# Attention output multiplied by a SiLU feed-forward branch, plus the residual

A Trainium2 kernel in raw Bass for eight cores, and a series of changes to it. Each change is traced through the code, then its result is given.

Each core handles two sequences of 2048 rows in 128-row blocks: rows are normalised, transposed on the tensor engine through `PS` and split into bf16 high and low parts, from which Q, K, V and the low-rank projection are built. In the main loop `scores` fills the four banks of `PS`, the scalar engine takes the exponential into `A_sb` and copies it to `Ah`, and the vector engine forms `Al`. SP's transposing DMAs move `Ah` and `Al` into the double-buffered `ATh` and `ATl`, which `av` consumes one block behind the scores; `wo` projects its result two blocks behind them. The feed-forward product in `W[0]` and `W[1]` gates the projected attention output in `G`, and GpSimd adds the residual held in `xio` before SP stores it. All five engines are ordered only by explicit semaphores whose counts run on across both sequences.

## The inputs

The reference program's inputs, by name, type and shape, before any split over the cores:

~~~text
L0_attn_x: float32 [16, 2048, 1024]
L0_attn_head_dim_mask: int32 [128]
L0_attn_w_q: float32 [1024, 128]
L0_attn_w_k: float32 [1024, 128]
L0_attn_w_v: float32 [1024, 128]
L0_attn_w_o: float32 [128, 1024]
L0_ffn_kernel: float32 [1024, 1024]
L0_ffn_bias: float32 [1024]
L0_ffn_a: float32 [1024, 16]
L0_ffn_b: float32 [16, 1024]
~~~

## The kernel

This version passes the check below.

~~~python
import contextlib
import numpy as np
import concourse.bass as bass
import concourse.mybir as mybir
from concourse.bass_utils import run_bass_kernel_spmd
F32 = mybir.dt.float32
BF16 = mybir.dt.bfloat16
I32 = mybir.dt.int32
Alu = mybir.AluOpType
Act = mybir.ActivationFunctionType
AX = mybir.AxisListType
NCORES = 8
SEQ_PER_CORE = 2
S = 2048
D = 1024
NTB = S // 128
NG = S // 512
NKC = D // 128
VA = 144
C_ATT = float(np.float32(1.0) / np.sqrt(np.float32(128.0)))
LN_EPS = 1e-5
ROUND = 12582912.0
def build_nc():
    nc = bass.Bass("TRN2", target_bir_lowering=False)
    x_hbm = nc.dram_tensor("x", [SEQ_PER_CORE * S, D], F32, kind="ExternalInput")
    mask_hbm = nc.dram_tensor("mask", [128, 1], I32, kind="ExternalInput")
    wq_hbm = nc.dram_tensor("wq", [D, 128], F32, kind="ExternalInput")
    wk_hbm = nc.dram_tensor("wk", [D, 128], F32, kind="ExternalInput")
    wv_hbm = nc.dram_tensor("wv", [D, 128], F32, kind="ExternalInput")
    wo_hbm = nc.dram_tensor("wo", [128, D], F32, kind="ExternalInput")
    kern_hbm = nc.dram_tensor("kern", [D, D], F32, kind="ExternalInput")
    bias_hbm = nc.dram_tensor("fbias", [1, D], F32, kind="ExternalInput")
    a_hbm = nc.dram_tensor("la", [D, 16], F32, kind="ExternalInput")
    b_hbm = nc.dram_tensor("lb", [16, D], F32, kind="ExternalInput")
    y_hbm = nc.dram_tensor("y", [SEQ_PER_CORE * S, D], F32, kind="ExternalOutput")
    ctx = contextlib.ExitStack()
    def sb(name, shape, dtype):
        return ctx.enter_context(nc.sbuf_tensor(name, shape, dtype))
    def sem(name):
        return ctx.enter_context(nc.semaphore(name))
    identf = sb("identf", [128, 128], F32)
    identb = sb("identb", [128, 128], BF16)
    wq_h = sb("wq_h", [128, D], BF16); wq_l = sb("wq_l", [128, D], BF16)
    wk_h = sb("wk_h", [128, D], BF16); wk_l = sb("wk_l", [128, D], BF16)
    va_h = sb("va_h", [128, NKC * VA], BF16); va_l = sb("va_l", [128, NKC * VA], BF16)
    wo_h = sb("wo_h", [128, D], BF16); wo_l = sb("wo_l", [128, D], BF16)
    q_sb = sb("q_sb", [128, NKC * D], BF16)
    bst = sb("bst", [128, D], BF16)
    maskr = sb("maskr", [128, 1], I32)
    maskf = sb("maskf", [128, 1], F32)
    epsb = sb("epsb", [128, 1], F32)
    km = sb("km", [128, NKC], F32)
    kmaxc = sb("kmaxc", [128, 1], F32)
    ksc = sb("ksc", [1, 4], F32)
    invsc = sb("invsc", [128, 3], F32)
    bnst = sb("bnst", [128, 8 * 12], F32)
    mv = sb("mv", [128, 2 * NTB * 2], F32)
    lnv = sb("lnv", [128, 4], F32)
    rstd = sb("rstd", [128, 2 * NTB], F32)
    nm2 = sb("nm2", [128, 4], F32)
    nmax = sb("nmax", [128, 2], F32)
    asum2 = sb("asum2", [128, 4], F32)
    asum = sb("asum", [128, 2], F32)
    arec = sb("arec", [128, 2], F32)
    rs = sb("rs", [128, 2 * NTB], F32)
    xin = [sb(f"xin{i}", [128, D], F32) for i in range(4)]
    xn = [sb(f"xn{i}", [128, D], F32) for i in range(2)]
    xTh = sb("xTh", [128, NKC * S], BF16); xTl = sb("xTl", [128, NKC * S], BF16)
    Qh = sb("Qh", [128, S], BF16); Ql = sb("Ql", [128, S], BF16)
    Kh = sb("Kh", [128, S], BF16); Kl = sb("Kl", [128, S], BF16)
    Vh = sb("Vh", [128, S], BF16); Vl = sb("Vl", [128, S], BF16)
    xat = [sb(f"xat{i}", [128, 512], BF16) for i in range(2)]
    xstk = sb("xstk", [128, S], BF16)
    hTh = sb("hTh", [128, 128], BF16); hTl = sb("hTl", [128, 128], BF16)
    G = [sb(f"G{i}", [128, D], F32) for i in range(2)]
    tanh_sb = sb("tanh_sb", [128, D], F32)
    xio = [sb(f"xio{i}", [128, D], F32) for i in range(2)]
    arena = sb("arena", [128, NKC * D], F32)
    arena_at = nc.lookup_mloc(arena).addr
    A_sb = nc.alloc_sbuf_tensor_at("A_sb", [128, S], F32, offset=arena_at)
    Ah = nc.alloc_sbuf_tensor_at("Ah", [128, S], BF16, offset=arena_at + 8192)
    Al = nc.alloc_sbuf_tensor_at("Al", [128, S], BF16, offset=arena_at + 12288)
    ATh = [nc.alloc_sbuf_tensor_at(f"ATh{i}", [128, S], BF16, offset=arena_at + 16384 + 4096 * i)
           for i in range(2)]
    ATl = [nc.alloc_sbuf_tensor_at(f"ATl{i}", [128, S], BF16, offset=arena_at + 24576 + 4096 * i)
           for i in range(2)]
    wst = G
    a_st = nc.alloc_sbuf_tensor_at("a_st", [128, 128], F32, offset=nc.lookup_mloc(xio[0]).addr)
    iof = nc.alloc_sbuf_tensor_at("iof", [128, 128], I32, offset=nc.lookup_mloc(xio[0]).addr + 512)
    iop = nc.alloc_sbuf_tensor_at("iop", [128, 128], I32, offset=nc.lookup_mloc(xio[0]).addr + 1024)
    krow = nc.alloc_sbuf_tensor_at("krow", [1, 128], F32, offset=nc.lookup_mloc(xio[0]).addr + 1536)
    onesr = nc.alloc_sbuf_tensor_at("onesr", [1, 128], F32, offset=nc.lookup_mloc(xio[0]).addr + 2048)
    b_st = tanh_sb
    PS = ctx.enter_context(nc.psum_tensor("PS", [128, 2048], F32))
    W = [ctx.enter_context(nc.psum_tensor(f"W{i}", [128, 512], F32)) for i in range(4)]
    ld_x = [sem(f"ld_x{i}") for i in range(4)]
    ld_res = [sem(f"ld_res{i}") for i in range(2)]
    st_y = [sem(f"st_y{i}") for i in range(2)]
    ld_w = [sem(f"ld_w{i}") for i in range(2)]
    ld_wv, ld_wo = sem("ld_wv"), sem("ld_wo")
    ld_k = [sem(f"ld_k{i}") for i in range(4)]
    ld_a, ld_mask, ld_b = sem("ld_a"), sem("ld_mask"), sem("ld_b")
    t_a = [sem(f"t_a{i}") for i in range(2)]
    p_tx = sem("p_tx")
    p_q, p_k, p_va, p_xt = sem("p_q"), sem("p_k"), sem("p_va"), sem("p_xt")
    p_kt, p_kb = sem("p_kt"), sem("p_kb")
    p_s = sem("p_s")
    p_f = sem("p_f")
    p_av, p_wo = sem("p_av"), sem("p_wo")
    v_id, v_ones, v_eps, v_mask, v_wom = (
        sem("v_id"), sem("v_ones"), sem("v_eps"), sem("v_mask"), sem("v_wom"))
    v_amax, v_kmax, v_krow, v_kM, v_krec, v_inv, v_sc, v_is = (
        sem("v_amax"), sem("v_kmax"), sem("v_krow"), sem("v_kM"), sem("v_krec"), sem("v_inv"),
        sem("v_sc"), sem("v_is"))
    v_kr, v_kq, v_bh, v_bst = sem("v_kr"), sem("v_kq"), sem("v_bh"), sem("v_bst")
    v_bn, v_mv, v_xn, v_xl = sem("v_bn"), sem("v_mv"), sem("v_xn"), sem("v_xl")
    v_ql, v_kl, v_vl, v_xal, v_xt = (
        sem("v_ql"), sem("v_kl"), sem("v_vl"), sem("v_xal"), sem("v_xt"))
    v_mx, v_nm, v_al, v_as, v_rc, v_rs = (
        sem("v_mx"), sem("v_nm"), sem("v_al"), sem("v_as"), sem("v_rc"), sem("v_rs"))
    v_g, v_hl, v_w = sem("v_g"), sem("v_hl"), sem("v_w")
    a_ln, a_rstd, a_xh = sem("a_ln"), sem("a_rstd"), sem("a_xh")
    a_qh, a_kh, a_vh, a_xah = sem("a_qh"), sem("a_kh"), sem("a_vh"), sem("a_xah")
    a_exp, a_ah, a_th, a_hh = sem("a_exp"), sem("a_ah"), sem("a_th"), sem("a_hh")
    g_iota, g_set, g_whi, g_wlo, g_ahi, g_alo, g_out = (
        sem("g_iota"), sem("g_set"), sem("g_whi"), sem("g_wlo"), sem("g_ahi"), sem("g_alo"),
        sem("g_out"))
    def xT_of(t, b):
        q = b % NTB
        return t.rearrange("p (c t) -> p c t", t=S)[:, :, q * 128:(q + 1) * 128]
    def xT_chunk(t, c, b):
        q = b % NTB
        return t[:, c * S + q * 128:c * S + (q + 1) * 128]
    def chunks(t):
        return t.rearrange("p (c t) -> p c t", t=128)
    def va_of(psum):
        return psum[:, 0:2 * VA].rearrange("p (i n) -> p i n", i=2)
    def sync_program(e):
        def x_load(b):
            if b >= 4:
                e.wait_ge(v_xn, b - 3)
            e.dma_start(xin[b % 4][:, :], x_hbm[b * 128:(b + 1) * 128, :]).then_inc(ld_x[b % 4], 16)
        def res_load(b):
            if b == 0:
                e.wait_ge(g_alo, 1)
                e.wait_ge(v_id, 2)
                e.wait_ge(v_kM, 1)
                e.wait_ge(p_kb, 1)
            if b >= 2:
                e.wait_ge(st_y[b % 2], 16 * (b // 2))
            e.dma_start(xio[b % 2][:, :], x_hbm[b * 128:(b + 1) * 128, :]).then_inc(ld_res[b % 2], 16)
        def a_transposes(b):
            for h in range(2):
                hs = slice(h * 1024, (h + 1) * 1024)
                e.wait_ge(v_al, 2 * b + h + 1)
                if b >= 2:
                    e.wait_ge(p_av, b - 1)
                e.dma_start_transpose(chunks(ATh[b % 2][:, hs]), Ah[:, hs]).then_inc(t_a[h], 16)
                e.dma_start_transpose(chunks(ATl[b % 2][:, hs]), Al[:, hs]).then_inc(t_a[h], 16)
        def y_store(b):
            e.wait_ge(g_out, b + 1)
            e.dma_start(y_hbm[b * 128:(b + 1) * 128, :], xio[b % 2][:, :]).then_inc(st_y[b % 2], 16)
        for b in range(NTB):
            x_load(b)
        for s in range(SEQ_PER_CORE):
            b0 = s * NTB
            if s == 0:
                for b in range(NTB, NTB + 4):
                    x_load(b)
            else:
                for b in range(b0 + 4, b0 + NTB):
                    x_load(b)
            for b in range(b0, b0 + NTB):
                if b >= b0 + 2:
                    y_store(b - 2)
                a_transposes(b)
                res_load(b)
            y_store(b0 + NTB - 2)
            y_store(b0 + NTB - 1)
        for i in range(2):
            e.wait_ge(st_y[i], 16 * NTB)
    def tensor_program(e):
        def x_transposes(b):
            e.wait_ge(v_xn, b + 1)
            h = b % 2
            if b == NTB or b == NTB + 1:
                e.wait_ge(a_exp, 2 * (NTB - 1) + h + 1)
            elif b >= 2:
                e.wait_ge(v_xl, b - 1)
            for c in range(NKC):
                mm = e.matmul(PS[:, h * 1024 + c * 128:h * 1024 + (c + 1) * 128],
                              xn[h][:, c * 128:(c + 1) * 128], identf[:, :],
                              start=c % 4 == 0, stop=c % 4 == 3, is_transpose=True)
            mm.then_inc(p_tx, 1)
        def proj(g, w_h, w_l, ps, done):
            gc = (g % NG) * 512
            for c in range(NKC):
                e.matmul(ps[:, :], w_h[:, c * 128:(c + 1) * 128],
                         xTh[:, c * S + gc:c * S + gc + 512], start=c == 0, stop=False)
                e.matmul(ps[:, :], w_l[:, c * 128:(c + 1) * 128],
                         xTh[:, c * S + gc:c * S + gc + 512], start=False, stop=False)
                mm = e.matmul(ps[:, :], w_h[:, c * 128:(c + 1) * 128],
                              xTl[:, c * S + gc:c * S + gc + 512], start=False, stop=c == NKC - 1)
            mm.then_inc(done, 1)
        def v_and_xa(g, i):
            ps = W[2 + i]
            for j in range(2):
                b = g * 4 + 2 * i + j
                out = ps[:, j * VA:(j + 1) * VA]
                for c in range(NKC):
                    hi, lo = va_h[:, c * VA:(c + 1) * VA], va_l[:, c * VA:(c + 1) * VA]
                    e.matmul(out, xT_chunk(xTh, c, b), hi, start=c == 0, stop=False)
                    e.matmul(out, xT_chunk(xTh, c, b), lo, start=False, stop=False)
                    mm = e.matmul(out, xT_chunk(xTl, c, b), hi, start=False, stop=c == NKC - 1)
            mm.then_inc(p_va, 1)
        def xa_transposes(g):
            e.wait_ge(v_xal, 2 * g + 2)
            e.wait_ge(v_kl, g + 1)
            if g == 0:
                e.wait_ge(g_set, 7)
            ps = W[1][:, 0:256].bitcast(BF16)
            for i in range(4):
                mm = e.matmul(ps[:, i * 128:(i + 1) * 128], xat[g % 2][:, i * 128:(i + 1) * 128],
                              identb[:, :], start=True, stop=True, is_transpose=True)
            mm.then_inc(p_xt, 1)
        def scores(b):
            q = b % NTB
            qs = slice(q * 128, (q + 1) * 128)
            for j in range(4):
                ks = slice(j * 512, (j + 1) * 512)
                if q == 0:
                    if j == 0:
                        e.wait_ge(v_ql, (b // NTB + 1) * NG)
                        e.wait_ge(v_kl, (b // NTB + 1) * NG)
                    e.wait_ge(v_xl, b + 15 + j // 2)
                else:
                    e.wait_ge(a_exp, 2 * (b - 1) + j // 2 + 1)
                e.matmul(PS[:, ks], Qh[:, qs], Kh[:, ks], start=True, stop=False)
                e.matmul(PS[:, ks], Qh[:, qs], Kl[:, ks], start=False, stop=False)
                mm = e.matmul(PS[:, ks], Ql[:, qs], Kh[:, ks], start=False, stop=True)
                if j % 2 == 1:
                    mm.then_inc(p_s, 1)
        def ffn(b, h):
            q = b % NTB
            if b == 0 and h == 0:
                e.wait_ge(v_kq, NKC)
                e.wait_ge(v_bst, 1)
            if q == 0 and h == 0:
                e.wait_ge(v_xt, (b // NTB + 1) * NG)
            if q > 0:
                e.wait_ge(v_g, 2 * (b - 1) + h + 1)
            ps = W[h][:, :]
            for c in range(NKC):
                mv_ = q_sb[:, c * D + h * 512:c * D + (h + 1) * 512]
                e.matmul(ps, xT_chunk(xTh, c, b), mv_, start=c == 0, stop=False)
                e.matmul(ps, xT_chunk(xTl, c, b), mv_, start=False, stop=False)
            e.matmul(ps, xstk[:, q * 128:(q + 1) * 128], bst[:, h * 512:(h + 1) * 512],
                     start=False, stop=True).then_inc(p_f, 1)
        def av(b):
            if b % NTB == 0:
                e.wait_ge(v_vl, (b // NTB + 1) * 8)
                e.wait_ge(v_xal, (b // NTB + 1) * 8)
            else:
                e.wait_ge(v_w, 2 * b)
                e.wait_ge(v_hl, b)
            out = W[3][:, 0:128]
            for k in range(16):
                ks = slice(k * 128, (k + 1) * 128)
                if k % 8 == 0:
                    e.wait_ge(t_a[k // 8], 32 * (b + 1))
                e.matmul(out, Vh[:, ks], ATh[b % 2][:, ks], start=k == 0, stop=False)
                e.matmul(out, Vl[:, ks], ATh[b % 2][:, ks], start=False, stop=False)
                mm = e.matmul(out, Vh[:, ks], ATl[b % 2][:, ks], start=False, stop=k == 15)
            mm.then_inc(p_av, 1)
        def wo(b):
            for h in range(2):
                hs = slice(h * 512, (h + 1) * 512)
                if h == 0:
                    e.wait_ge(v_hl, b + 1)
                    if b == 0:
                        e.wait_ge(g_wlo, 4)
                    if b % NTB > 0:
                        e.wait_ge(v_w, 2 * (b - 1) + 1)
                ps = W[2 + h][:, :]
                e.matmul(ps, hTh[:, :], wo_h[:, hs], start=True, stop=False)
                e.matmul(ps, hTh[:, :], wo_l[:, hs], start=False, stop=False)
                e.matmul(ps, hTl[:, :], wo_h[:, hs], start=False, stop=True).then_inc(p_wo, 1)
        e.wait_ge(v_id, 2)
        for b in range(4):
            x_transposes(b)
        for s in range(SEQ_PER_CORE):
            for it in range(NG):
                g = s * NG + it
                nb = (g + 1) * 4 if it + 1 < NG else None
                e.wait_ge(a_xh, g * 4 + 4)
                e.wait_ge(v_xl, g * 4 + 4)
                if g == 0:
                    e.wait_ge(g_wlo, 1)
                elif it > 0:
                    e.wait_ge(v_ql, g)
                else:
                    e.wait_ge(v_g, 2 * (s * NTB - 1) + 1)
                proj(g, wq_h, wq_l, W[0], p_q)
                if nb:
                    x_transposes(nb)
                if it > 0:
                    xa_transposes(g - 1)
                if g == 0:
                    e.wait_ge(g_wlo, 3)
                    e.wait_ge(g_alo, 1)
                elif it > 0:
                    e.wait_ge(v_vl, 2 * g - 1)
                    e.wait_ge(v_xal, 2 * g - 1)
                else:
                    e.wait_ge(v_w, 2 * (s * NTB - 1) + 1)
                v_and_xa(g, 0)
                if nb:
                    x_transposes(nb + 1)
                if s == 0 and it == 1:
                    e.wait_ge(v_kmax, 1)
                    e.wait_ge(v_xt, 1)
                    e.matmul(W[1][0:1, 0:128], kmaxc[:, :], identf[:, :], start=True, stop=True,
                             is_transpose=True).then_inc(p_kt, 1)
                if s == 0 and it == 2:
                    e.wait_ge(v_sc, 1)
                    e.wait_ge(v_ones, 1)
                    e.wait_ge(v_xt, 2)
                    e.matmul(W[1][:, 0:3], onesr[0:1, :], ksc[0:1, 0:3], start=True,
                             stop=True).then_inc(p_kb, 1)
                if it > 0:
                    e.wait_ge(v_vl, 2 * g)
                    e.wait_ge(v_xal, 2 * g)
                elif s > 0:
                    e.wait_ge(v_w, 2 * s * NTB)
                v_and_xa(g, 1)
                if nb:
                    x_transposes(nb + 2)
                if g == 0:
                    e.wait_ge(g_wlo, 2)
                elif it == 0:
                    e.wait_ge(v_g, 2 * s * NTB)
                else:
                    e.wait_ge(v_xt, g)
                if s == 0 and it == 1:
                    e.wait_ge(v_krow, 1)
                if s == 0 and it == 2:
                    e.wait_ge(v_is, 1)
                proj(g, wk_h, wk_l, W[1], p_k)
                if nb:
                    x_transposes(nb + 3)
            xa_transposes(s * NG + NG - 1)
            b0 = s * NTB
            for b in range(b0, b0 + NTB):
                scores(b)
                if b >= b0 + 2:
                    wo(b - 2)
                ffn(b, 0)
                ffn(b, 1)
                if b > b0:
                    av(b - 1)
            if s == 0:
                x_transposes(NTB)
                x_transposes(NTB + 1)
            wo(b0 + NTB - 2)
            av(b0 + NTB - 1)
            wo(b0 + NTB - 1)
            if s == 0:
                x_transposes(NTB + 2)
                x_transposes(NTB + 3)
    def vector_program(e):
        def stats(b):
            e.wait_ge(ld_x[b % 4], 16 * (b // 4 + 1))
            r = b % 8 * 12
            if b >= 8:
                e.wait_ge(v_mv, b - 7)
            for h in range(2):
                e.bn_stats(bnst[:, r + h * 6:r + (h + 1) * 6],
                           xin[b % 4][:, h * 512:(h + 1) * 512]).then_inc(v_bn, 1)
            e.wait_ge(v_bn, 2 * b + 2)
            e.bn_aggr(mv[:, 2 * b:2 * b + 2], bnst[:, r:r + 12]).then_inc(v_mv, 1)
        def normalize(b):
            e.wait_ge(a_rstd, b // 4 + 1)
            if b >= 2:
                e.wait_ge(p_tx, b - 1)
            e.tensor_scalar(xn[b % 2][:, :], xin[b % 4][:, :], mv[:, 2 * b:2 * b + 1],
                            rstd[:, b:b + 1], Alu.subtract, Alu.mult).then_inc(v_xn, 1)
        def x_low(b):
            h = b % 2
            e.wait_ge(a_xh, b + 1)
            e.tensor_tensor(xT_of(xTl, b), chunks(PS[:, h * 1024:(h + 1) * 1024]), xT_of(xTh, b),
                            Alu.subtract).then_inc(v_xl, 1)
        def va_low(g, i):
            n = 2 * g + i + 1
            tb = (g % NG) * 4 + 2 * i
            src = va_of(W[2 + i])
            e.wait_ge(a_vh, n)
            e.wait_ge(a_xah, n)
            e.tensor_tensor(Vl[:, tb * 128:(tb + 2) * 128].rearrange("p (i n) -> p i n", i=2),
                            src[:, :, 0:128],
                            Vh[:, tb * 128:(tb + 2) * 128].rearrange("p (i n) -> p i n", i=2),
                            Alu.subtract).then_inc(v_vl, 1)
            xv = xat[g % 2][:, i * 256:(i + 1) * 256].rearrange("p (i n) -> p i n", i=2)
            e.tensor_tensor(xv[:, :, 16:32], src[:, :, 128:144], xv[:, :, 0:16],
                            Alu.subtract).then_inc(v_xal, 1)
        def xa_copy(g):
            gc = (g % NG) * 512
            e.wait_ge(p_xt, g + 1)
            e.tensor_copy(xstk[:, gc:gc + 512], W[1][:, 0:256].bitcast(BF16)).then_inc(v_xt, 1)
        def kernel_max(i):
            e.wait_ge(ld_k[i], 16)
            e.tensor_reduce(km[:, 2 * i:2 * i + 2],
                            arena[:, i * 2048:(i + 1) * 2048].rearrange("p (c n) -> p c n", c=2),
                            AX.X, Alu.max, apply_absolute_value=True).then_inc(v_amax, 1)
        def kernel_chunk(c):
            ch = arena[:, c * D:(c + 1) * D]
            e.tensor_scalar(ch, ch, invsc[:, 0:1], ROUND, Alu.mult, Alu.add).then_inc(v_kr, 1)
            e.wait_ge(v_kr, c + 1)
            e.tensor_scalar(q_sb[:, c * D:(c + 1) * D], ch, ROUND, None,
                            Alu.subtract).then_inc(v_kq, 1)
        def stacked_b():
            e.wait_ge(ld_b, 16 * 5)
            e.tensor_scalar(bst[:, :], b_st[:, :], invsc[:, 0:1], None, Alu.mult).then_inc(v_bh, 1)
            e.wait_ge(v_bh, 1)
            e.scalar_tensor_tensor(bst[32:64, :], b_st[32:64, :], invsc[32:64, 0:1], bst[32:64, :],
                                   Alu.mult, Alu.subtract)
            e.scalar_tensor_tensor(bst[96:128, :], b_st[96:128, :], invsc[96:128, 0:1],
                                   bst[96:128, :], Alu.mult, Alu.subtract).then_inc(v_bst, 1)
        def w_half(b, h):
            e.wait_ge(p_wo, 2 * b + h + 1)
            hs = slice(h * 512, (h + 1) * 512)
            if h == 0:
                e.wait_ge(v_rs, b + 1)
                e.wait_ge(v_g, 2 * b + 2)
            e.scalar_tensor_tensor(G[b % 2][:, hs], W[2 + h][:, :], rs[:, b:b + 1],
                                   G[b % 2][:, hs], Alu.mult, Alu.mult).then_inc(v_w, 1)
        def gate(b, h):
            hs = slice(h * 512, (h + 1) * 512)
            e.wait_ge(a_th, 2 * b + h + 1)
            if h == 0 and b >= 2:
                e.wait_ge(g_out, b - 1)
            if b < 2 and h == 0:
                e.wait_ge(g_wlo, 4)
            e.scalar_tensor_tensor(G[b % 2][:, hs], tanh_sb[:, hs], 1.0, W[h][:, :], Alu.add,
                                   Alu.mult).then_inc(v_g, 1)
        def h_low(b):
            e.wait_ge(a_hh, b + 1)
            e.tensor_tensor(hTl[:, :], W[3][:, 0:128], hTh[:, :], Alu.subtract).then_inc(v_hl, 1)
        e.wait_ge(g_iota, 1)
        e.tensor_tensor(identf[:, :], iof[:, :], iop[:, :], Alu.is_equal).then_inc(v_id, 1)
        e.tensor_tensor(identb[:, :], iof[:, :], iop[:, :], Alu.is_equal).then_inc(v_id, 1)
        e.memset(onesr[:, :], 1.0).then_inc(v_ones, 1)
        e.memset(epsb[:, :], LN_EPS).then_inc(v_eps, 1)
        for b in range(4):
            stats(b)
        e.wait_ge(ld_mask, 16)
        e.tensor_copy(maskf[:, :], maskr[:, :]).then_inc(v_mask, 1)
        normalize(0)
        normalize(1)
        for s in range(SEQ_PER_CORE):
            b0 = s * NTB
            x_low(b0)
            normalize(b0 + 2)
            x_low(b0 + 1)
            normalize(b0 + 3)
            x_low(b0 + 2)
            x_low(b0 + 3)
            for b in range(b0 + 4, b0 + 8):
                stats(b)
            if s == 0:
                e.wait_ge(ld_wo, 16)
                e.wait_ge(v_mask, 1)
                e.tensor_scalar(wst[1][:, :], wst[1][:, :], maskf[:, 0:1], None,
                                Alu.mult).then_inc(v_wom, 1)
            for it in range(NG):
                g = s * NG + it
                qcols = slice(it * 512, (it + 1) * 512)
                nb = (g + 1) * 4 if it + 1 < NG else None
                if nb:
                    normalize(nb)
                    normalize(nb + 1)
                e.wait_ge(a_qh, g + 1)
                e.scalar_tensor_tensor(Ql[:, qcols], W[0][:, :], C_ATT, Qh[:, qcols], Alu.mult,
                                       Alu.subtract).then_inc(v_ql, 1)
                if nb:
                    x_low(nb)
                    normalize(nb + 2)
                if it > 0:
                    xa_copy(g - 1)
                if s == 0 and it == 1:
                    for i in range(4):
                        kernel_max(i)
                    e.wait_ge(v_amax, 4)
                    e.tensor_reduce(kmaxc[:, :], km[:, :], AX.X, Alu.max).then_inc(v_kmax, 1)
                va_low(g, 0)
                if nb:
                    x_low(nb + 1)
                    normalize(nb + 3)
                if s == 0 and it == 1:
                    e.wait_ge(p_kt, 1)
                    e.tensor_copy(krow[:, :], W[1][0:1, 0:128]).then_inc(v_krow, 1)
                    e.wait_ge(v_krow, 1)
                    e.tensor_reduce(ksc[0:1, 3:4], krow[:, :], AX.X, Alu.max).then_inc(v_kM, 1)
                    e.wait_ge(v_kM, 1)
                    e.reciprocal(ksc[0:1, 3:4], ksc[0:1, 3:4]).then_inc(v_krec, 1)
                    e.wait_ge(v_krec, 1)
                    e.tensor_scalar(ksc[0:1, 0:1], ksc[0:1, 3:4], 7.0, None,
                                    Alu.mult).then_inc(v_inv, 1)
                    e.wait_ge(v_inv, 1)
                    e.reciprocal(ksc[0:1, 1:2], ksc[0:1, 0:1]).then_inc(v_inv, 1)
                    e.wait_ge(v_inv, 2)
                    e.tensor_scalar(ksc[0:1, 2:3], ksc[0:1, 1:2], 0.5, None,
                                    Alu.mult).then_inc(v_sc, 1)
                if s == 0 and it == 2:
                    e.wait_ge(p_kb, 1)
                    e.tensor_copy(invsc[:, :], W[1][:, 0:3]).then_inc(v_is, 1)
                va_low(g, 1)
                if nb:
                    x_low(nb + 2)
                e.wait_ge(a_kh, g + 1)
                e.tensor_tensor(Kl[:, qcols], W[1][:, :], Kh[:, qcols],
                                Alu.subtract).then_inc(v_kl, 1)
                if nb:
                    x_low(nb + 3)
                if it + 2 < NG:
                    for b in range((g + 2) * 4, (g + 2) * 4 + 4):
                        stats(b)
                if s == 0 and it == 2:
                    e.wait_ge(v_is, 1)
                    stacked_b()
                    for c in range(4):
                        kernel_chunk(c)
                if s == 0 and it == 3:
                    for c in range(4, 8):
                        kernel_chunk(c)
            xa_copy(s * NG + NG - 1)
            for b in range(b0, b0 + NTB):
                i = b % 2
                for h in range(2):
                    e.wait_ge(p_s, 2 * b + h + 1)
                    e.tensor_reduce(nm2[:, 2 * i + h:2 * i + h + 1], PS[:, h * 1024:(h + 1) * 1024],
                                    AX.X, Alu.max).then_inc(v_mx, 1)
                e.wait_ge(v_mx, 2 * b + 2)
                e.tensor_reduce(nmax[:, i:i + 1], nm2[:, 2 * i:2 * i + 2], AX.X, Alu.max,
                                negate=True).then_inc(v_nm, 1)
                if b >= b0 + 2:
                    w_half(b - 2, 0)
                    w_half(b - 2, 1)
                for h in range(2):
                    hs = slice(h * 1024, (h + 1) * 1024)
                    e.wait_ge(a_ah, 2 * b + h + 1)
                    if b >= 1:
                        e.wait_ge(t_a[h], 32 * b)
                    e.tensor_tensor(Al[:, hs], A_sb[:, hs], Ah[:, hs],
                                    Alu.subtract).then_inc(v_al, 1)
                gate(b, 0)
                e.tensor_tensor(asum[:, i:i + 1], asum2[:, 2 * i:2 * i + 1],
                                asum2[:, 2 * i + 1:2 * i + 2], Alu.add).then_inc(v_as, 1)
                e.wait_ge(v_as, b + 1)
                e.reciprocal(arec[:, i:i + 1], asum[:, i:i + 1]).then_inc(v_rc, 1)
                e.wait_ge(v_rc, b + 1)
                e.tensor_scalar(rs[:, b:b + 1], arec[:, i:i + 1], invsc[:, 2:3], None,
                                Alu.mult).then_inc(v_rs, 1)
                gate(b, 1)
                if b > b0:
                    h_low(b - 1)
                if s == 0 and b == NTB - 3:
                    for n in range(NTB, NTB + 4):
                        stats(n)
            if s == 0:
                normalize(NTB)
                normalize(NTB + 1)
            w_half(b0 + NTB - 2, 0)
            w_half(b0 + NTB - 2, 1)
            h_low(b0 + NTB - 1)
            w_half(b0 + NTB - 1, 0)
            w_half(b0 + NTB - 1, 1)
    def scalar_program(e):
        def inv_std(g):
            e.wait_ge(v_mv, 4 * g + 4)
            if g == 0:
                e.wait_ge(v_eps, 1)
            if g > 0:
                e.wait_ge(a_rstd, g)
            var = mv[:, 8 * g:8 * g + 8].rearrange("p (b n) -> p b n", n=2)[:, :, 1]
            e.activation(lnv[:, :], var, Act.Ln, bias=epsb[:, 0:1], scale=1.0).then_inc(a_ln, 1)
            e.wait_ge(a_ln, g + 1)
            e.activation(rstd[:, 4 * g:4 * g + 4], lnv[:, :], Act.Exp, bias=0.0,
                         scale=-0.5).then_inc(a_rstd, 1)
        def x_high(b):
            h = b % 2
            e.wait_ge(p_tx, b + 1)
            e.copy(xT_of(xTh, b), chunks(PS[:, h * 1024:(h + 1) * 1024])).then_inc(a_xh, 1)
        def h_high(b):
            e.wait_ge(p_av, b + 1)
            if b >= 1:
                e.wait_ge(p_wo, 2 * b)
            e.copy(hTh[:, :], W[3][:, 0:128]).then_inc(a_hh, 1)
        def va_high(g, i):
            tb = (g % NG) * 4 + 2 * i
            src = va_of(W[2 + i])
            e.wait_ge(p_va, 2 * g + i + 1)
            e.copy(Vh[:, tb * 128:(tb + 2) * 128].rearrange("p (i n) -> p i n", i=2),
                   src[:, :, 0:128]).then_inc(a_vh, 1)
            if g >= 2:
                e.wait_ge(p_xt, g - 1)
            elif g == 0 and i == 0:
                e.wait_ge(g_set, 3)
            xv = xat[g % 2][:, i * 256:(i + 1) * 256].rearrange("p (i n) -> p i n", i=2)
            e.copy(xv[:, :, 0:16], src[:, :, 128:144])
            e.copy(xv[:, :, 32:48], src[:, :, 128:144]).then_inc(a_xah, 1)
        e.dma_start(wst[0].rearrange("p (c n) -> p c n", c=NKC),
                    wq_hbm.rearrange("(c p) n -> p c n", p=128)).then_inc(ld_w[0], 16)
        e.dma_start(wst[1].rearrange("p (c n) -> p c n", c=NKC),
                    wk_hbm.rearrange("(c p) n -> p c n", p=128)).then_inc(ld_w[1], 16)
        e.dma_start(a_st.rearrange("p (c r) -> p c r", c=NKC),
                    a_hbm.rearrange("(c p) r -> p c r", p=128)).then_inc(ld_a, 16)
        e.dma_start(maskr[:, :], mask_hbm[:, :]).then_inc(ld_mask, 16)
        inv_std(0)
        for s in range(SEQ_PER_CORE):
            b0 = s * NTB
            for b in range(b0, b0 + 4):
                x_high(b)
            inv_std(s * NG + 1)
            for it in range(NG):
                g = s * NG + it
                qcols = slice(it * 512, (it + 1) * 512)
                nb = (g + 1) * 4 if it + 1 < NG else None
                e.wait_ge(p_q, g + 1)
                e.activation(Qh[:, qcols], W[0][:, :], Act.Copy, bias=0.0,
                             scale=C_ATT).then_inc(a_qh, 1)
                if nb:
                    x_high(nb)
                va_high(g, 0)
                if nb:
                    x_high(nb + 1)
                va_high(g, 1)
                if nb:
                    x_high(nb + 2)
                e.wait_ge(p_k, g + 1)
                e.copy(Kh[:, qcols], W[1][:, :]).then_inc(a_kh, 1)
                if nb:
                    x_high(nb + 3)
                if it + 2 < NG:
                    inv_std(g + 2)
            for b in range(b0, b0 + NTB):
                i = b % 2
                for h in range(2):
                    if h == 0:
                        e.wait_ge(v_nm, b + 1)
                        if b == 0:
                            e.wait_ge(v_kq, NKC)
                        if b >= 1:
                            e.wait_ge(v_al, 2 * b)
                        if b >= 2:
                            e.wait_ge(v_as, b - 1)
                    e.activation(A_sb[:, h * 1024:(h + 1) * 1024],
                                 PS[:, h * 1024:(h + 1) * 1024], Act.Exp, bias=nmax[:, i:i + 1],
                                 scale=1.0,
                                 accum_out=asum2[:, 2 * i + h:2 * i + h + 1]).then_inc(a_exp, 1)
                def gate_tanh(h):
                    hs = slice(h * 512, (h + 1) * 512)
                    e.wait_ge(p_f, 2 * b + h + 1)
                    if b == 0:
                        e.wait_ge(v_bst, 1)
                    else:
                        e.wait_ge(v_g, 2 * b + h - 1)
                    e.activation(tanh_sb[:, hs], W[h][:, :], Act.Tanh, bias=0.0,
                                 scale=invsc[:, 2:3]).then_inc(a_th, 1)
                for h in range(2):
                    hs = slice(h * 1024, (h + 1) * 1024)
                    e.wait_ge(a_exp, 2 * b + h + 1)
                    if b >= 1:
                        e.wait_ge(t_a[h], 32 * b)
                    e.copy(Ah[:, hs], A_sb[:, hs]).then_inc(a_ah, 1)
                gate_tanh(0)
                gate_tanh(1)
                if b > b0:
                    h_high(b - 1)
                if s == 0 and b == NTB - 2:
                    inv_std(NG)
            h_high(b0 + NTB - 1)
    def gpsimd_program(e):
        e.iota(iof[:, :], [[1, 128]], channel_multiplier=0)
        e.iota(iop[:, :], [[0, 128]], channel_multiplier=1).then_inc(g_iota, 1)
        e.memset(b_st[:, :], 0.0).then_inc(g_set, 1)
        e.wait_ge(g_set, 1)
        for r in range(3):
            e.dma_start(b_st[16 * r:16 * r + 16, :], b_hbm[:, :]).then_inc(ld_b, 16)
        for r in (64, 96):
            e.dma_start(b_st[r:r + 1, :], bias_hbm[:, :]).then_inc(ld_b, 16)
        e.wait_ge(ld_w[0], 16)
        e.tensor_copy(wq_h[:, :], wst[0][:, :]).then_inc(g_whi, 1)
        e.wait_ge(g_whi, 1)
        e.tensor_tensor(wq_l[:, :], wst[0][:, :], wq_h[:, :], Alu.subtract).then_inc(g_wlo, 1)
        e.wait_ge(g_wlo, 1)
        e.dma_start(wst[0].rearrange("p (c n) -> p c n", c=NKC),
                    wv_hbm.rearrange("(c p) n -> p c n", p=128)).then_inc(ld_wv, 16)
        e.wait_ge(ld_w[1], 16)
        e.tensor_copy(wk_h[:, :], wst[1][:, :]).then_inc(g_whi, 1)
        e.wait_ge(g_whi, 2)
        e.tensor_tensor(wk_l[:, :], wst[1][:, :], wk_h[:, :], Alu.subtract).then_inc(g_wlo, 1)
        e.wait_ge(g_wlo, 2)
        e.dma_start(wst[1][:, :], wo_hbm[:, :]).then_inc(ld_wo, 16)
        ah = va_h.rearrange("p (c n) -> p c n", n=VA)[:, :, 128:VA]
        al = va_l.rearrange("p (c n) -> p c n", n=VA)[:, :, 128:VA]
        av_ = a_st.rearrange("p (c r) -> p c r", c=NKC)
        e.wait_ge(ld_a, 16)
        e.tensor_copy(ah, av_).then_inc(g_ahi, 1)
        e.wait_ge(g_ahi, 1)
        e.tensor_tensor(al, av_, ah, Alu.subtract).then_inc(g_alo, 1)
        vh = va_h.rearrange("p (c n) -> p c n", n=VA)[:, :, 0:128]
        vl = va_l.rearrange("p (c n) -> p c n", n=VA)[:, :, 0:128]
        e.wait_ge(ld_wv, 16)
        e.tensor_copy(vh, chunks(wst[0])).then_inc(g_whi, 1)
        e.wait_ge(g_whi, 3)
        e.tensor_tensor(vl, chunks(wst[0]), vh, Alu.subtract).then_inc(g_wlo, 1)
        for t in xat:
            tv = t.rearrange("p (i n) -> p i n", i=4)
            e.memset(t[:, :], 0.0).then_inc(g_set, 1)
        e.wait_ge(g_set, 3)
        for t in xat:
            tv = t.rearrange("p (i n) -> p i n", i=4)
            e.memset(tv[:, :, 64:65], 1.0).then_inc(g_set, 1)
            e.memset(tv[:, :, 96:97], 1.0).then_inc(g_set, 1)
        for i in range(4):
            e.dma_start(arena[:, i * 2048:(i + 1) * 2048].rearrange("p (c n) -> p c n", c=2),
                        kern_hbm[i * 256:(i + 1) * 256, :].rearrange("(c p) n -> p c n", p=128)
                        ).then_inc(ld_k[i], 16)
        e.wait_ge(v_wom, 1)
        e.tensor_copy(wo_h[:, :], wst[1][:, :]).then_inc(g_whi, 1)
        e.wait_ge(g_whi, 4)
        e.tensor_tensor(wo_l[:, :], wst[1][:, :], wo_h[:, :], Alu.subtract).then_inc(g_wlo, 1)
        for b in range(SEQ_PER_CORE * NTB):
            e.wait_ge(v_w, 2 * b + 2)
            e.wait_ge(ld_res[b % 2], 16 * (b // 2 + 1))
            e.tensor_tensor(xio[b % 2][:, :], G[b % 2][:, :], xio[b % 2][:, :],
                            Alu.add).then_inc(g_out, 1)
    with ctx:
        with nc.Block() as block:
            block.sync(sync_program)
            block.tensor(tensor_program)
            block.vector(vector_program)
            block.scalar(scalar_program)
            block.gpsimd(gpsimd_program)
    return nc
_NC_CACHE = None
def kernel(L0_attn_x, L0_attn_head_dim_mask, L0_attn_w_q, L0_attn_w_k,
           L0_attn_w_v, L0_attn_w_o, L0_ffn_kernel, L0_ffn_bias, L0_ffn_a,
           L0_ffn_b):
    global _NC_CACHE
    x = np.ascontiguousarray(np.asarray(L0_attn_x, dtype=np.float32))
    mask = np.ascontiguousarray(
        np.asarray(L0_attn_head_dim_mask, dtype=np.int32).reshape(128, 1))
    wq = np.ascontiguousarray(np.asarray(L0_attn_w_q, dtype=np.float32))
    wk = np.ascontiguousarray(np.asarray(L0_attn_w_k, dtype=np.float32))
    wv = np.ascontiguousarray(np.asarray(L0_attn_w_v, dtype=np.float32))
    wo = np.ascontiguousarray(np.asarray(L0_attn_w_o, dtype=np.float32))
    kern = np.ascontiguousarray(np.asarray(L0_ffn_kernel, dtype=np.float32))
    fbias = np.ascontiguousarray(
        np.asarray(L0_ffn_bias, dtype=np.float32).reshape(1, D))
    la = np.ascontiguousarray(np.asarray(L0_ffn_a, dtype=np.float32))
    lb = np.ascontiguousarray(np.asarray(L0_ffn_b, dtype=np.float32))
    if _NC_CACHE is None:
        _NC_CACHE = build_nc()
    nc = _NC_CACHE
    in_maps = []
    for c in range(NCORES):
        xs = np.ascontiguousarray(
            x[c * SEQ_PER_CORE:(c + 1) * SEQ_PER_CORE].reshape(
                SEQ_PER_CORE * S, D))
        in_maps.append({
            "x": xs, "mask": mask, "wq": wq, "wk": wk, "wv": wv, "wo": wo,
            "kern": kern, "fbias": fbias, "la": la, "lb": lb,
        })
    res = run_bass_kernel_spmd(nc, in_maps, core_ids=list(range(NCORES)))
    out = np.concatenate([np.asarray(r["y"]).reshape(SEQ_PER_CORE, S, D)
                          for r in res.results], axis=0)
    return out.astype(np.float32)
~~~

## The check

Each version is built for the chip and then run in the instruction-level simulator with its race detector on. The run must end, and the outputs must be finite and agree with the reference within bounds. A version can fail by a data race (a PSUM bank conflict among them), a semaphore race, a deadlock, NaN or inf, wrong values, a read of memory that it has not written, or a refusal by the build. The simulator fills memory that was never written with NaN and refuses most reads of bytes that still belong to an earlier tile.

## Change 1, to the kernel above

~~~diff
--- before.py
+++ after.py
@@ -670,7 +670,7 @@
                     hs = slice(h * 1024, (h + 1) * 1024)
                     e.wait_ge(a_exp, 2 * b + h + 1)
                     if b >= 1:
-                        e.wait_ge(t_a[h], 32 * b)
+                        e.wait_ge(t_a[(b - 1) % 2], 64 * ((b - 1) // 2) + 32 * (h + 1))
                     e.copy(Ah[:, hs], A_sb[:, hs]).then_inc(a_ah, 1)
                 gate_tanh(0)
                 gate_tanh(1)
~~~

The scalar engine's wait before it copies into `Ah[:, hs]` now picks its `t_a` semaphore by the parity of block `b - 1` and counts 64 per two blocks, while `a_transposes` is unchanged. Two things are to be checked: whether the awaited `t_a` count shows that block `b - 1`'s transpose of that `Ah` half has finished, and whether each awaited count is reachable before that copy.

`a_transposes(n)` adds 16 to `t_a[h]` twice, so half `h` of block `n` is complete at `32 * (n + 1)`. For odd `b`, half 0 awaits `t_a[0]` at `32 * b`, its own pair. Half 1 awaits `t_a[0]` at `32 * (b + 1)`: block `b`'s half 0, queued on SP behind block `b - 1`'s half 1. Both span 128 partitions and so all 16 engines. The Trainium skill ("DMA: Bandwidth & Descriptors") states that within one engine's queue a later completion means the earlier descriptor has finished reading, so `Ah` is free.

For even `b`, half 1 awaits `t_a[1]` at `32 * b`, its own pair. Half 0 awaits only `t_a[1]` at `32 * (b - 1)`, but the scalar engine already passed `t_a[0] >= 32 * b` at half 1 of block `b - 1`.

Only odd `b`, half 1, looks ahead. Block `b`'s half-0 transposes need `v_al >= 2 * b + 1`, supplied through the half-0 copy already issued, and `p_av >= b - 1`, from `av(b - 2)`. `y_store(b - 2)` needs `wo(b - 2)`, which follows `scores(b)`. None needs the half-1 copy, so every count is reachable.

Verdict: it passes the check.

Result: the version passed the check.

## Change 2, on top of change 1

~~~diff
--- before.py
+++ after.py
@@ -155,8 +155,8 @@
                 e.wait_ge(v_al, 2 * b + h + 1)
                 if b >= 2:
                     e.wait_ge(p_av, b - 1)
-                e.dma_start_transpose(chunks(ATh[b % 2][:, hs]), Ah[:, hs]).then_inc(t_a[h], 16)
-                e.dma_start_transpose(chunks(ATl[b % 2][:, hs]), Al[:, hs]).then_inc(t_a[h], 16)
+                e.dma_start_transpose(chunks(ATh[b % 2][:, hs]), Ah[:, hs]).then_inc(t_a[b % 2], 16)
+                e.dma_start_transpose(chunks(ATl[b % 2][:, hs]), Al[:, hs]).then_inc(t_a[b % 2], 16)
         def y_store(b):
             e.wait_ge(g_out, b + 1)
             e.dma_start(y_hbm[b * 128:(b + 1) * 128, :], xio[b % 2][:, :]).then_inc(st_y[b % 2], 16)
@@ -257,6 +257,7 @@
             e.matmul(ps, xstk[:, q * 128:(q + 1) * 128], bst[:, h * 512:(h + 1) * 512],
                      start=False, stop=True).then_inc(p_f, 1)
         def av(b):
+            e.wait_ge(t_a[b % 2], 64 * (b // 2 + 1))
             if b % NTB == 0:
                 e.wait_ge(v_vl, (b // NTB + 1) * 8)
                 e.wait_ge(v_xal, (b // NTB + 1) * 8)
@@ -266,8 +267,6 @@
             out = W[3][:, 0:128]
             for k in range(16):
                 ks = slice(k * 128, (k + 1) * 128)
-                if k % 8 == 0:
-                    e.wait_ge(t_a[k // 8], 32 * (b + 1))
                 e.matmul(out, Vh[:, ks], ATh[b % 2][:, ks], start=k == 0, stop=False)
                 e.matmul(out, Vl[:, ks], ATh[b % 2][:, ks], start=False, stop=False)
                 mm = e.matmul(out, Vh[:, ks], ATl[b % 2][:, ks], start=False, stop=k == 15)
@@ -549,7 +548,7 @@
                     hs = slice(h * 1024, (h + 1) * 1024)
                     e.wait_ge(a_ah, 2 * b + h + 1)
                     if b >= 1:
-                        e.wait_ge(t_a[h], 32 * b)
+                        e.wait_ge(t_a[(b - 1) % 2], 64 * ((b - 1) // 2) + 32 * (h + 1))
                     e.tensor_tensor(Al[:, hs], A_sb[:, hs], Ah[:, hs],
                                     Alu.subtract).then_inc(v_al, 1)
                 gate(b, 0)
~~~

The transposes now raise `t_a[b % 2]`, `av` waits once for all four of its block, and the vector engine's wait before writing `Al` takes the parity form. Two things are to be checked: whether `t_a` at 32 into a block's 64 shows that both half-0 transposes have finished reading `Ah` and `Al`, and whether `av`'s wait covers every `ATh` and `ATl` column it reads.

SP issues block 0's half-0 pair once `v_al` reaches 1 and the half-1 pair once it reaches 2; no line makes the second pair wait for the first. All four add 16 to `t_a[0]`, 64 in total. At `b = 1`, `h = 0` the scalar engine awaits `64 * 0 + 32 * 1` = 32, having already passed `e.wait_ge(v_al, 2 * b)`, so all four may be in flight.

The Trainium skill ("DMA: Bandwidth & Descriptors") states that each engine posts its own +1, and that DMAs in flight on one semaphore fill each other's count. Eight engines done with all four transposes give 32 while the other eight still have half 0 of `Ah` to read. The wait does not single out the half-0 pair. The vector engine's wait before `Al` has the same fault, but it stands behind `a_ah` at 3, which this very copy supplies.

`av(b)` awaits `64 * (b // 2 + 1)`, the full total through block `b`; block `b + 2` cannot add to it before `p_av` reaches `b + 1`. All 16 column groups are covered there. The count of 32 is a semaphore race.

Verdict: it fails with a semaphore race.

Result: the version failed with a semaphore race.

~~~text
SemaphoreRace: Activation (I-7256) waits for semaphore $119 t_a0 >= 32, which can be met by SP (I-95) (incremented it to 16), SP (I-96) (incremented it to 32) and also by SP (I-98) (incremented it to 48), SP (I-99) (incremented it to 64): on hardware the wait may pass after either.
~~~

## Change 3, to the kernel above

~~~diff
--- before.py
+++ after.py
@@ -184,7 +184,7 @@
             e.wait_ge(v_xn, b + 1)
             h = b % 2
             if b == NTB or b == NTB + 1:
-                e.wait_ge(a_exp, 2 * (NTB - 1) + h + 1)
+                e.wait_ge(v_al, 2 * (NTB - 1) + h + 1)
             elif b >= 2:
                 e.wait_ge(v_xl, b - 1)
             for c in range(NKC):
@@ -234,7 +234,7 @@
                         e.wait_ge(v_kl, (b // NTB + 1) * NG)
                     e.wait_ge(v_xl, b + 15 + j // 2)
                 else:
-                    e.wait_ge(a_exp, 2 * (b - 1) + j // 2 + 1)
+                    e.wait_ge(v_al, 2 * (b - 1) + j // 2 + 1)
                 e.matmul(PS[:, ks], Qh[:, qs], Kh[:, ks], start=True, stop=False)
                 e.matmul(PS[:, ks], Qh[:, qs], Kl[:, ks], start=False, stop=False)
                 mm = e.matmul(PS[:, ks], Ql[:, qs], Kh[:, ks], start=False, stop=True)
~~~

The tensor engine now waits on `v_al` instead of `a_exp` before `scores` and two of the `x_transposes` overwrite `PS`. Two things are to be checked: whether the awaited `v_al` count implies that the exponential has finished reading that half of `PS`, and whether the `Al` subtraction of block `b - 1` can complete without tensor work queued behind `scores(b)`.

`v_al` rises once per half, so `2 * (b - 1) + j // 2 + 1` is the `Al` subtraction of block `b - 1`, half `j // 2`. That subtraction waits for the same count of `a_ah`, and the copy raising `a_ah` waits for the same count of `a_exp`, which the exponential raises on completion. The exponential itself waited for `v_nm`, so the vector engine's maxima over `PS` are done too. For `x_transposes(NTB)` and `x_transposes(NTB + 1)` the counts 31 and 32 are block 15's two halves. Every reader of that half of `PS` has finished.

In block `b - 1` the vector engine reaches the subtraction after `w_half(b - 3, 1)`, which needs `wo(b - 3)`; the tensor engine issues that before `scores(b)`. It also needs `t_a[h]` at `32 * (b - 1)`, the transposes of block `b - 2`, which await `p_av` at `b - 3`, hence `av(b - 4)`. The scalar engine's earlier work needs `ffn(b - 2, 1)` and `av(b - 3)`, both queued earlier. Before the two `x_transposes`, block 15's subtractions need `wo(13)`, also queued earlier. Nothing awaited lies behind the waiting tensor engine.

Verdict: it passes the check.

Result: the version passed the check.

## Change 4, to the kernel above

~~~diff
--- before.py
+++ after.py
@@ -155,8 +155,8 @@
                 e.wait_ge(v_al, 2 * b + h + 1)
                 if b >= 2:
                     e.wait_ge(p_av, b - 1)
-                e.dma_start_transpose(chunks(ATh[b % 2][:, hs]), Ah[:, hs]).then_inc(t_a[h], 16)
-                e.dma_start_transpose(chunks(ATl[b % 2][:, hs]), Al[:, hs]).then_inc(t_a[h], 16)
+                e.dma_start_transpose(chunks(ATh[b % 2][:, hs]), Ah[:, hs]).then_inc(t_a[b % 2], 16)
+                e.dma_start_transpose(chunks(ATl[b % 2][:, hs]), Al[:, hs]).then_inc(t_a[b % 2], 16)
         def y_store(b):
             e.wait_ge(g_out, b + 1)
             e.dma_start(y_hbm[b * 128:(b + 1) * 128, :], xio[b % 2][:, :]).then_inc(st_y[b % 2], 16)
~~~

The four transposes of a block now raise `t_a[b % 2]` rather than `t_a[h]`, and the waits on `t_a` keep their indices and counts. Two things are to be checked: whether `av`'s waits on `t_a[k // 8]` show that the `ATh` and `ATl` half it reads has landed, and whether the waits before rewriting `Ah` and `Al` show that block `b - 1`'s transposes of that half have finished.

Block 0's four transposes now all add 16 to `t_a[0]`, 64 in total, while `t_a[1]` first rises with block 1. `av(0)` awaits `t_a[0]` at 32 before `k = 0` and `t_a[1]` at 32 before `k = 8`. The first count is only half of what block 0 posts, and the second counts block 1's transposes, so neither names the half about to be read.

At `b = 1`, `h = 0` the scalar engine awaits `t_a[0]` at `32 * b` = 32 before rewriting `Ah`. It has passed `e.wait_ge(v_al, 2 * b)`, so SP may have issued both halves of block 0. The Trainium skill ("DMA: Bandwidth & Descriptors") states that a DMA's engines each post a separate +1 and that DMAs in flight on one semaphore fill each other's count. Eight engines that finished all four transposes make 32 while eight others have yet to read half 0.

This wait is met before the vector engine's, which stands behind `a_ah` at 3, supplied by this copy; `av(0)` stands behind the 34 matmuls of `ffn(1, 0)` and `ffn(1, 1)`. The copy can therefore overwrite `Ah` under a running transpose: a semaphore race.

Verdict: it fails with a semaphore race.

Result: the version failed with a semaphore race.

~~~text
SemaphoreRace: Activation (I-7288) waits for semaphore $119 t_a0 >= 32, which can be met by SP (I-95) (incremented it to 16), SP (I-96) (incremented it to 32) and also by SP (I-98) (incremented it to 48), SP (I-99) (incremented it to 64): on hardware the wait may pass after either.
~~~

## Change 5, to the kernel above

~~~diff
--- before.py
+++ after.py
@@ -561,19 +561,17 @@
                 e.tensor_scalar(rs[:, b:b + 1], arec[:, i:i + 1], invsc[:, 2:3], None,
                                 Alu.mult).then_inc(v_rs, 1)
                 gate(b, 1)
-                if b > b0:
-                    h_low(b - 1)
+                if i == 1:
+                    h_low(b // 2)
                 if s == 0 and b == NTB - 3:
                     for n in range(NTB, NTB + 4):
                         stats(n)
             if s == 0:
                 normalize(NTB)
                 normalize(NTB + 1)
-            w_half(b0 + NTB - 2, 0)
-            w_half(b0 + NTB - 2, 1)
-            h_low(b0 + NTB - 1)
-            w_half(b0 + NTB - 1, 0)
-            w_half(b0 + NTB - 1, 1)
+            for b in (b0 + NTB - 2, b0 + NTB - 1):
+                w_half(b, 0)
+                w_half(b, 1)
     def scalar_program(e):
         def inv_std(g):
             e.wait_ge(v_mv, 4 * g + 4)
~~~

The vector engine now calls `h_low(b // 2)` on odd blocks only, and the closing `h_low` call of each sequence is dropped while both `w_half` pairs remain. Two things are to be checked: whether `v_hl` reaches every count that `wo` and `av` await, before the vector engine itself waits on `p_wo`, and whether `hTl` holds the low part of block `b` when `wo(b)` reads it.

`h_low(b // 2)` runs at the end of odd blocks: block 1 issues `h_low(0)`, block 3 issues `h_low(1)`. After block 2, `v_hl` is therefore 1. `wo(0)` awaits 1 and `av(1)` awaits 1, so the tensor engine passes both in iteration 2. In iteration 3, after `scores(3)`, `wo(1)` awaits `v_hl` at 2.

In its block 3 the vector engine meets `w_half(1, 0)` first, which awaits `p_wo` at `2 * 1 + 0 + 1` = 3. `p_wo` is 2 from `wo(0)`, and the third increment comes from `wo(1)`. `h_low(1)`, which would raise `v_hl` to 2, is issued only after `gate(3, 1)`, behind that wait. The tensor engine waits for the vector engine and the vector engine for the tensor engine: the circle is closed.

`hTl` is right for `wo(0)`, since `h_low(0)` subtracts block 0's `hTh` from `W[3]`. While `wo(1)` stands, `hTl` still holds block 0 and is not read. A second fault lies further on: the first sequence issues only 8 `h_low` calls, while `wo(8)` awaits 9. Block 3 stops the program long before that.

Verdict: it deadlocks.

Result: the version deadlocked.

~~~text
DeadlockException: Deadlock detected!
simulate(): machine quiescent with 5 timeline(s) still parked — deadlock:
  Core 0: PE waits for DVE, DVE waits for PE.
  Core 0: PE is stuck at I-1590 (EventSemaphore, just before kernel.py:285): v_hl (Sem165) is 1 and must be >= 2. DVE I-6069 (TensorTensor, kernel.py:447) would add 1, but comes 23 instructions after I-6046, where DVE is stuck; 14 more instructions would add to it.
  Core 0: DVE is stuck at I-6046 (EventSemaphore, just before kernel.py:434): p_wo (Sem131) is 2 and must be >= 3. PE I-1594 (Matmult, kernel.py:287) would add 1, but comes 4 instructions after I-1590, where PE is stuck; 61 more instructions would add to it.
[cut]
~~~
